# A change to a kernel

A Trainium2 kernel in raw Bass. Each change is traced through the code before it is run; then its result is given, and at the end why.

## The inputs

From the reference program:

~~~python
kernel_name = 'mk_conv_seq_d2_conv_nhwc128_r4_c4fa64'
~~~

The reference program's inputs, by name, type and shape:

~~~text
x: float32 [1, 64, 64, 32]
L0_conv_tm_ln_in_w: float32 [2, 32]
L0_conv_tm_ln_in_b: float32 [2, 32]
L0_conv_tm_ap_w: float32 [2, 32, 32]
L0_conv_tm_ap_b: float32 [2, 32]
L0_conv_tm_ag_w: float32 [2, 32, 32]
L0_conv_tm_ag_b: float32 [2, 32]
L0_conv_tm_bp_w: float32 [2, 32, 32]
L0_conv_tm_bp_b: float32 [2, 32]
L0_conv_tm_bg_w: float32 [2, 32, 32]
L0_conv_tm_bg_b: float32 [2, 32]
L0_conv_tm_g_w: float32 [2, 32, 32]
L0_conv_tm_g_b: float32 [2, 32]
L0_conv_tm_lnout_w: float32 [2, 32]
L0_conv_tm_lnout_b: float32 [2, 32]
L0_conv_tm_zo_w: float32 [2, 32, 32]
L0_conv_tm_zo_b: float32 [2, 32]
L0_conv_ta_ln_w: float32 [2, 32]
L0_conv_ta_ln_b: float32 [2, 32]
L0_conv_ta_q_w: float32 [2, 32, 128]
L0_conv_ta_k_w: float32 [2, 32, 128]
L0_conv_ta_v_w: float32 [2, 32, 128]
L0_conv_ta_b_w: float32 [2, 32, 4]
L0_conv_ta_g_w: float32 [2, 32, 128]
L0_conv_ta_g_b: float32 [2, 128]
L0_conv_ta_o_w: float32 [2, 128, 32]
L0_conv_ta_o_b: float32 [2, 32]
L0_conv_pt_ln_w: float32 [32]
L0_conv_pt_ln_b: float32 [32]
L0_conv_pt_1_w: float32 [32, 128]
L0_conv_pt_1_b: float32 [128]
L0_conv_pt_2_w: float32 [128, 32]
L0_conv_pt_2_b: float32 [32]
L1_conv_w1: float32 [32, 8]
L1_conv_b1: float32 [8]
L1_conv_gamma: float32 [8]
L1_conv_beta: float32 [8]
L1_conv_mean: float32 [8]
L1_conv_var: float32 [8]
L1_conv_w2: float32 [8, 200]
L1_conv_b2: float32 [200]
~~~

## The kernel

This version passes the check below. Parts that the changes do not touch are left out, as marked.

~~~python
from contextlib import ExitStack
import concourse.bass as bass
from concourse import mybir
ALU = mybir.AluOpType
ACT = mybir.ActivationFunctionType
F32 = mybir.dt.float32
F32R = mybir.dt.float32r
AX_X = mybir.AxisListType.X
N = 64
C = 32
GB = 128 // C
RB = N // GB
F = RB * N
HALF = F // 2
HB = RB // 2
H = 4
CH = C // 2
TAPS = 25
KS = 5
PAD = KS // 2
G8 = 8
PW = N + 2 * PAD
PH = RB + 2 * PAD
VEC = {}
for _s in range(2):
    for _n in ("lnin_w", "lnin_b", "lnout_w", "lnout_b", "zb"):
        VEC[f"tm{_s}_{_n}"] = len(VEC)
    for _n in ("ln_w", "ln_b", "ob"):
        VEC[f"ta{_s}_{_n}"] = len(VEC)
for _n in ("pt_w", "pt_b", "pt_b1", "pt_b2", "bn_b1", "bn_gamma", "bn_beta", "bn_mean", "bn_var",
           "tm0_gb", "tm1_gb", "ta0_gb", "ta1_gb",
           "eps5", "eps5x16", "eps3", "mask_g0", "mask_g1", "lo_z", "lo_w", "lo_q", "lo_pair", "lo_row"):
    VEC[_n] = len(VEC)
VEC["b2"] = len(VEC)
NVEC = VEC["b2"] + TAPS
TAW = 2 * 128 + GB * H + C
CONST = ("ident", "center", "mean", "bdscale", "pair")
def build_program(nc, z_rows, z_cols, vecs, consts, selrow, tm_w, tm_rows, ta_w, ta_qk, pt_w, inv_w1, inv_w2, out):
    with ExitStack() as ctx:
        def sb(name, cols, dt=F32, parts=128):
            return ctx.enter_context(nc.sbuf_tensor(name, [parts, cols], dt))
        signals = {}
        NORMS = ("tm0_ln", "tm0_lng", "tm0_lno", "tm1_ln", "tm1_lno", "ta0_ln", "ta1_ln", "pt_ln")
        RAISES = {"abproj": 8, "abtanh": 8, "ab": 8, "t": 4, "tB_act": 1, "tB_dve": 1, "bhi": 1, "braw": 32, "bias_hop": 16,
                  "yproj": 8, "y_act": 4, "y_dve": 4, "fill": 16, "fill_act": 16, "opened": 8, "xhi": 1, "xlo": 1, "xstacked": 16 * GB * 4}
        RAISES.update({k: 16 for k in ("scores", "max", "shifted", "exp", "sum", "rinv", "probs", "ptrans", "PT", "av", "avout", "og")})
        def shared(name):
            for norm in NORMS:
                if name.startswith(norm + "_"):
                    return "ln_" + name[len(norm) + 1:], 2 * NORMS.index(norm)
            for kind in ("tm", "ta"):
                if name[:2] == kind and name[2] in "01" and name[3] == "_":
                    return kind + name[3:], int(name[2]) * RAISES.get(name[4:], 2)
            return name, 0
        def sig(name):
            name = shared(name)[0]
            if name not in signals:
                signals[name] = ctx.enter_context(nc.semaphore(name))
            return signals[name]
        def at(name, count):
            return shared(name)[1] + count
        psum = ctx.enter_context(nc.psum_tensor("psum", [128, 8 * HALF], F32))
        bank = [psum[:, i * HALF:(i + 1) * HALF] for i in range(8)]
        z0R = sb("z0R", F)
        z0T = sb("z0T", F)
        vec = sb("vec", NVEC)
        cst = sb("cst", 128 * len(CONST))
        selraw = sb("selraw", 128, parts=2)
        tmw = sb("tmw", 2 * 768)
        taw = sb("taw", 2 * TAW)
        ptw = sb("ptw", 160)
        ivw1 = sb("ivw1", 128)
        def V(name):
            return vec[:, VEC[name]:VEC[name] + 1]
        def K(name):
            i = CONST.index(name)
            return cst[:, 128 * i:128 * i + 128]
        halfgb = sb("halfgb", 4)
        selr = sb("selr", 128, F32R, parts=2)
        rows = sb("rows", 2 * 512, F32R, parts=2)
        pairr = sb("pairr", 128, F32R)
        wyh = sb("wyh", 2 * H * 128)
        wohalf = sb("wohalf", 2 * C)
        wvg = sb("wvg", 2 * 256, F32R)
        bnscale = sb("bnscale", 4)
        w2s = sb("w2s", TAPS * 128, F32R)
        xstack = sb("xstack", GB * F, F32R)
        Y = sb("Y", H * F)
        xbd = sb("xbd", RB * 128)
        vals = sb("vals", 8 * HALF)
        gth = sb("gth", GB * F)
        og = sb("og", GB * F)
        braw = sb("braw", H * N)
        bhi = sb("bhi", H * N, F32R)
        bst = sb("bst", 2 * H * N, F32R)
        mx = sb("mx", 16 * 8)
        rsum = sb("rsum", 16 * 8)
        rinv = sb("rinv", 16 * 8)
        NE = 4
        soft = sb("soft", 8 * HALF)
        E_ = [soft[:, i * HALF:(i + 1) * HALF] for i in range(NE)]
        PN = [soft[:, i * HALF:(i + 1) * HALF] for i in (4, 5)]
        PT = [soft[:, i * HALF:(i + 1) * HALF] for i in (6, 7)]
        lnroom = sb("lnroom", 4 * F)
        sq, logv, rstd, xn = [[room[:, i * F:(i + 1) * F] for room in (lnroom, Y)] for i in range(4)]
        x = sb("x", F)
        y = sb("y", F)
        gate = sb("gate", F)
        gateR = sb("gateR", F)
        th = sb("th", F)
        xg = gateR
        xhi, xlo = th[:, :].bitcast(F32R), gateR[:, :].bitcast(F32R)
        wvghi = xstack[:, 0:512]
        abth = soft[:, 4 * HALF:5 * HALF]
        ab = xbd
        tP = og[0:64, 0:2 * F]
        tB = og[:, 2 * F:3 * F]
        upd = og[:, 3 * F:4 * F]
        brow = y[0:16, :]
        avout = [y[:, i * 256:(i + 1) * 256] for i in range(2)]
        z1T = sb("z1T", F)
        z1R = sb("z1R", F)
        z2R = sb("z2R", F)
        z2T, z4T, z3T = z0R, z0T, z1R
        perm = [vals[:, 0:F], vals[:, F:2 * F], gate]
        arrive = [vals[:, 2 * F:3 * F], vals[:, 3 * F:4 * F], z1T]
        qk = soft[0:32, 0:2 * 2 * H * 128]
        rowraw = gate[0:2, :]
        rowhi = th[0:2, :].bitcast(F32R)
        ivw2raw = gth[:, 0:TAPS * 128]
        w2hi = Y[:, 0:TAPS * 128].bitcast(F32R)
        hid = [og[:, i * HALF:(i + 1) * HALF] for i in range(4)]
        xpad = soft[:, 0:PH * PW]
        zr = og[:, 2 * F:3 * F]
        zhi = og[:, 3 * F:4 * F].bitcast(F32R)
        zst = sb("zst", F, F32R)
        NPROD, NSUM = 8, 4
        prod = [gth[:, i * F:(i + 1) * F] for i in range(4)] + [vals[:, i * F:(i + 1) * F] for i in range(4)]
        psums = [lnroom[:, i * F:(i + 1) * F] for i in range(NSUM)]
        res = Y[:, 0:F]
        hop = [nc.dram_tensor(f"hop{i}", (128, F), F32, kind="Internal").ap() for i in range(3)]
        bias_hop = [nc.dram_tensor(f"bias_hop{i}", (GB * H, F), F32, kind="Internal").ap() for i in range(2)]
        def half(buf, ch):
            return buf[:, ch * HALF:(ch + 1) * HALF]
        def raw_cols(ap):
            return ap.rearrange("p (n r g) -> p n g r", n=HB, g=GB)
        def sorted_cols(ap):
            return ap.rearrange("p (n g r) -> p n g r", n=HB, g=GB)
        xpad_v = xpad[:, :].rearrange("p (a b) -> p a b", b=PW)
        def window(ch, dr, dn):
            r0 = PAD + HB * ch + dr
            return xpad_v[:, r0:r0 + HB, PAD + dn:PAD + dn + N]
        def rows8(ap):
            return ap.rearrange("p (a b) -> p a b", b=N)
        TILES = 16
        LAG_P, LAG_A = 3, 4
        def tile_of(t):
            return t // 8, 2 * (t % 8)
        YBANKS = ((2, 3, 6, 7), (0, 1, 4, 5))
        FILL_STEPS = ((), (), (), ("v0", "g0"), ("v1", "g2"), ("v2",), ("v3", "g1"), ("v4", "g3"), ("v5",),
                      ("v6", "g4"), ("v7", "g6"), ("g5",), ("g7",))
        OUT_STEPS = {13: (0, 8), 16: (1, 12), TILES + LAG_A: (2, TILES)}
        FILL = [k for step in FILL_STEPS for k in step]
        def filled(kind):
            return FILL.index(kind) + 1
        def opened(kind):
            return [k for k in FILL if k[0] == "g"].index(kind) + 1
        TAP_ORDER = sorted(range(TAPS), key=lambda p: (p % KS != PAD, p))
        PAIRS = 11
        SUMS = [(2 * i, 2 * i + 1) for i in range(PAIRS)] + [(i,) for i in range(2 * PAIRS, TAPS)]
        def kern_banks(i):
            return psum[:, (2 + 2 * (i % 3)) * HALF:(4 + 2 * (i % 3)) * HALF]
        WARM_START, WARM_LN, WARM_HOP, WARM_HEAD, WARM_TAIL = 6, 5, 2, 2, 1
        LN = {
            "tm0_ln": (z0R, x, 0, (0, 1), (2, 3), "tm0_lnin", "eps5"),
            "tm0_lng": (z0T, xg, 1, (0, 1), (2, 3), "tm0_lnin", "eps5"),
            "tm0_lno": (tB, y, 0, (0, 1), (4, 5), "tm0_lnout", "eps5x16"),
            "tm1_ln": (z1T, x, 0, (0, 1), (2, 3), "tm1_lnin", "eps5"),
            "tm1_lno": (tB, y, 0, (0, 1), (4, 5), "tm1_lnout", "eps5x16"),
            "ta0_ln": (z2R, x, 0, (0, 1), (2, 3), "ta0_ln", "eps5"),
            "ta1_ln": (z3T, x, 0, (0, 1), (2, 3), "ta1_ln", "eps5"),
            "pt_ln": (z4T, x, 0, (0, 1), (2, 3), "pt", "eps5"),
        }
        block = ctx.enter_context(nc.Block())
        @block.sync
        def _(sp):
            sp.dma_start(z0R[:, :], z_rows).then_inc(sig("in_z0R"), 16)
            sp.dma_start(cst[:, :], consts).then_inc(sig("in_const"), 16)
            sp.dma_start(vec[:, :], vecs).then_inc(sig("in_vec"), 16)
            sp.dma_start(tmw[:, :], tm_w).then_inc(sig("in_tmw"), 16)
            sp.dma_start(z0T[:, :], z_cols).then_inc(sig("in_z0T"), 16)
            def relayout(i, name):
                sp.wait_ge(sig(f"{name}_permuted"), at(f"{name}_permuted", 1))
                sp.dma_start(hop[i][:, :], perm[i][:, :]).then_inc(sig(f"{name}_hop"), 16)
                sp.wait_ge(sig(f"{name}_hop"), at(f"{name}_hop", 16))
                for g in range(GB):
                    sp.dma_start(arrive[i][g * C:(g + 1) * C, :].rearrange("c (s f) -> c s f", s=GB),
                                 hop[i][:, g * RB * RB:(g + 1) * RB * RB].rearrange("(s c) f -> c s f", s=GB),
                                 ).then_inc(sig(f"{name}_arrived"), 16)
            relayout(0, "z1")
            relayout(1, "gate1")
            relayout(2, "z2")
            def stack(st, parts):
                for part in parts:
                    src, ready = (xhi, "xhi") if part < 2 else (xlo, "xlo")
                    sp.wait_ge(sig(f"{st}_{ready}"), at(f"{st}_{ready}", 1))
                    for g in range(GB):
                        sp.dma_start(xstack[part * C:(part + 1) * C, g * F:(g + 1) * F].bitcast(F32),
                                     src[g * C:(g + 1) * C, :].bitcast(F32)).then_inc(sig(f"{st}_xstacked"), 16)
            def attention(st, s):
                sp.wait_ge(sig(f"{st}_brow"), at(f"{st}_brow", 2))
                sp.dma_start(bias_hop[s][:, :], brow).then_inc(sig(f"{st}_bias_hop"), 16)
                stack(st, (0,))
                sp.wait_ge(sig(f"{st}_bias_hop"), at(f"{st}_bias_hop", 16))
                for part in range(2):
                    sp.dma_start(braw[part * N:(part + 1) * N, :].rearrange("q (h k) -> q h k", h=H),
                                 bias_hop[s].rearrange("(h g) (r k) -> (g r) h k", h=H, k=N)).then_inc(sig(f"{st}_braw"), 16)
                stack(st, (1, 2, 3))
            attention("ta0", 0)
            attention("ta1", 1)
            sp.wait_ge(sig("pt_z"), at("pt_z", 2))
            sp.dma_start(xpad_v[C:128, 0:PAD, :], xpad_v[0:128 - C, RB:RB + PAD, :]).then_inc(sig("halo"), 16)
            sp.dma_start(xpad_v[0:128 - C, PAD + RB:PH, :], xpad_v[C:128, PAD:2 * PAD, :]).then_inc(sig("halo"), 16)
            for ch in range(2):
                sp.wait_ge(sig("inv_result"), at("inv_result", ch + 1))
                sp.dma_start(out[:, ch * HALF:(ch + 1) * HALF], half(res, ch)).then_inc(sig("stored"), 16)
            sp.wait_ge(sig("stored"), at("stored", 32))
        @block.gpsimd
        def _(pool):
            pool.dma_start(selraw[:, :], selrow).then_inc(sig("in_rows"), 16)
            pool.dma_start(rowraw[:, :], tm_rows).then_inc(sig("in_rows"), 16)
            pool.dma_start(qk[:, :], ta_qk).then_inc(sig("in_qk"), 16)
            pool.dma_start(taw[:, :], ta_w).then_inc(sig("in_taw"), 16)
            pool.dma_start(ptw[:, :], pt_w).then_inc(sig("in_ptw"), 16)
            pool.dma_start(ivw1[:, :], inv_w1).then_inc(sig("in_ivw1"), 16)
            pool.dma_start(ivw2raw, inv_w2).then_inc(sig("in_ivw2"), 16)
            def permute(i, name, src, ready):
                pool.wait_ge(sig(ready), at(ready, 2))
                pool.tensor_copy(perm[i][:, :].rearrange("p (g n r) -> p r g n", g=GB, n=RB),
                                 src[:, :].rearrange("p (r g n) -> p r g n", g=GB, n=RB)).then_inc(sig(f"{name}_permuted"), 1)
            def settle(i, name, dst):
                pool.wait_ge(sig(f"{name}_arrived"), at(f"{name}_arrived", 16 * GB))
                pool.tensor_copy(dst[:, :].rearrange("p (r s n) -> p r s n", s=GB, n=RB),
                                 arrive[i][:, :].rearrange("p (s r n) -> p r s n", s=GB, n=RB)).then_inc(sig(f"{name}_settled"), 1)
            permute(0, "z1", z1T, "tm0_z")
            permute(1, "gate1", gate, "tm1_gate")
            settle(0, "z1", z1R)
            settle(1, "gate1", gateR)
            def attention(st):
                for t in range(TILES + LAG_A):
                    if t < TILES:
                        pool.wait_ge(sig(f"{st}_rinv"), at(f"{st}_rinv", t + 1))
                        if t >= 2:
                            pool.wait_ge(sig(f"{st}_ptrans"), at(f"{st}_ptrans", t - 1))
                        pool.tensor_tensor(
                            PN[t % 2][:, :].rearrange("p (a k) -> p a k", k=N),
                            E_[t % NE][:, :].rearrange("p (a k) -> p a k", k=N),
                            rinv[:, 8 * t:8 * t + 8].unsqueeze(2).broadcast_to([128, 8, N]), ALU.mult,
                        ).then_inc(sig(f"{st}_probs"), 1)
                    if t >= LAG_A:
                        u = t - LAG_A
                        gp, r = tile_of(u)
                        pos = slice(r * N, (r + 2) * N)
                        pair = slice(2 * gp, 2 * gp + 2)
                        pool.wait_ge(sig(f"{st}_opened"), at(f"{st}_opened", opened(f"g{2 * (2 * gp + 1) + r // HB}")))
                        pool.wait_ge(sig(f"{st}_avout"), at(f"{st}_avout", u + 1))
                        pool.tensor_tensor(
                            og[:, :].rearrange("p (g f) -> p g f", g=GB)[:, pair, pos],
                            gth[:, :].rearrange("p (g f) -> p g f", g=GB)[:, pair, pos],
                            avout[u % 2][:, :].rearrange("p (g f) -> p g f", g=2), ALU.mult).then_inc(sig(f"{st}_og"), 1)
            permute(2, "z2", z2R, "tm1_z")
            settle(2, "z2", z2T)
            attention("ta0")
            attention("ta1")
            pool.wait_ge(sig("ta1_probs"), at("ta1_probs", TILES))
            pool.memset(xpad[:, :], 0.0).then_inc(sig("xpad_zero"), 1)
            for i in range(PAIRS):
                pool.wait_ge(sig("inv_prod"), 2 * i + 2)
                if i >= NSUM:
                    pool.wait_ge(sig("inv_acc"), i - NSUM + 1)
                pool.tensor_tensor(psums[i % NSUM], prod[2 * i % NPROD], prod[(2 * i + 1) % NPROD], ALU.add).then_inc(sig("inv_sum"), 1)
        @block.scalar
        def _(act):
            def layer_norm(name, then_tanh=True):
                src, dst, sset, cb, vb, w, eps = LN[name]
                nc.scalar.preload_act_table_set("natural_log_exp_and_others")
                for ch in range(2):
                    act.wait_ge(sig(f"{name}_centered"), at(f"{name}_centered", ch + 1))
                    nc.scalar.activation(half(sq[sset], ch), bank[cb[ch]][:, :], ACT.Square).then_inc(sig(f"{name}_sq"), 1)
                for ch in range(2):
                    act.wait_ge(sig(f"{name}_var"), at(f"{name}_var", ch + 1))
                    nc.scalar.activation(half(logv[sset], ch), bank[vb[ch]][:, :], ACT.Ln, bias=V(eps)).then_inc(sig(f"{name}_logv"), 1)
                for ch in range(2):
                    act.wait_ge(sig(f"{name}_logv"), at(f"{name}_logv", ch + 1))
# ... lines 295 to 301 left out
            def ab_tanh(st):
                for u in range(8):
                    act.wait_ge(sig(f"{st}_abproj"), at(f"{st}_abproj", u + 1))
                    if u >= 2:
                        act.wait_ge(sig(f"{st}_ab"), at(f"{st}_ab", u - 1))
                    nc.scalar.activation(
                        abth[:, (u % 2) * 256:(u % 2) * 256 + 256].rearrange("p (g k) -> p g k", g=GB),
                        bank[4 + u % 4].rearrange("p (g k) -> p g k", g=GB)[:, :, 2 * C:4 * C],
                        ACT.Tanh, scale=0.5).then_inc(sig(f"{st}_abtanh"), 1)
# ... lines 311 to 330 left out
            def attention(st, s):
# ... lines 332 to 341 left out
                def fill(kind):
                    n = int(kind[1])
                    act.wait_ge(sig(f"{st}_fill"), at(f"{st}_fill", filled(kind)))
                    src = bank[6 + FILL.index(kind) % 2]
                    if kind[0] == "g":
                        op = nc.scalar.activation(gth[:, n * HALF:(n + 1) * HALF], src, ACT.Tanh,
                                                  bias=halfgb[:, 2 + s:3 + s], scale=0.5)
                    else:
                        op = nc.scalar.activation(vals[:, n * HALF:(n + 1) * HALF], src, ACT.Copy)
                    op.then_inc(sig(f"{st}_fill_act"), 1)
                for t in range(TILES + LAG_A):
                    if t < TILES:
                        act.wait_ge(sig(f"{st}_shifted"), at(f"{st}_shifted", t + 1))
                        nc.scalar.activation(E_[t % NE], E_[t % NE], ACT.Exp).then_inc(sig(f"{st}_exp"), 1)
                    if t >= LAG_A:
                        u = t - LAG_A
                        act.wait_ge(sig(f"{st}_av"), at(f"{st}_av", u + 1))
                        if u >= 2:
                            act.wait_ge(sig(f"{st}_og"), at(f"{st}_og", u - 1))
                        nc.scalar.activation(
                            avout[u % 2][:, :].rearrange("p (g a q) -> p a g q", g=2, a=2),
                            psum[:, 4 * HALF:6 * HALF].rearrange("p (a f) -> p a f", a=2)[:, :, 0:128].rearrange("p a (g q) -> p a g q", g=2),
                            ACT.Copy).then_inc(sig(f"{st}_avout"), 1)
                    if t < len(FILL_STEPS):
                        for kind in FILL_STEPS[t]:
                            fill(kind)
                    if LAG_P <= t < TILES + LAG_P:
                        u = t - LAG_P
                        act.wait_ge(sig(f"{st}_ptrans"), at(f"{st}_ptrans", u + 1))
                        if u >= 2:
# ... lines 372 to 386 left out
            for ch in range(2):
                act.wait_ge(sig("inv_acc"), len(SUMS))
                nc.scalar.activation(half(res, ch), bank[ch][:, :], ACT.Copy).then_inc(sig("inv_result"), 1)
        @block.vector
        def _(dve):
            def layer_norm(name):
                src, dst, sset, cb, vb, w, eps = LN[name]
                for ch in range(2):
                    dve.wait_ge(sig(f"{name}_rstd"), at(f"{name}_rstd", ch + 1))
                    nc.vector.tensor_tensor(half(xn[sset], ch), bank[cb[ch]][:, :], half(rstd[sset], ch),
                                            ALU.mult).then_inc(sig(f"{name}_xn"), 1)
                    dve.wait_ge(sig(f"{name}_xn"), at(f"{name}_xn", ch + 1))
                    nc.vector.tensor_scalar(half(dst, ch), half(xn[sset], ch), V(w + "_w"), V(w + "_b"),
                                            ALU.mult, ALU.add).then_inc(sig(f"{name}_x"), 1)
# ... lines 401 to 418 left out
            def involution_weights():
                dve.wait_ge(sig("in_ivw2"), at("in_ivw2", 16))
                nc.vector.tensor_copy(w2hi, ivw2raw).then_inc(sig("w2_hi"), 1)
                dve.wait_ge(sig("w2_hi"), at("w2_hi", 1))
                nc.vector.scalar_tensor_tensor(w2s[:, :], w2hi.bitcast(F32), V("lo_w"), ivw2raw,
                                               ALU.mult, ALU.add).then_inc(sig("w2_ready"), 1)
# ... lines 425 to 444 left out
            def ab_product(st):
                for u in range(8):
                    dve.wait_ge(sig(f"{st}_abtanh"), at(f"{st}_abtanh", u + 1))
                    for i2 in range(2):
                        for ch in range(2):
                            src = slice(64 * i2, 64 * i2 + 64)
                            last = nc.vector.scalar_tensor_tensor(
                                ab[64 * ch:64 * ch + 64, (2 * u + i2) * 128:(2 * u + i2 + 1) * 128].rearrange("p (g k) -> p g k", g=GB),
                                abth[src, (u % 2) * 256:(u % 2) * 256 + 256].rearrange("p (g k) -> p g k", g=GB)[:, :, C * ch:C * ch + C], 1.0,
                                bank[4 + u % 4][src, :].rearrange("p (g k) -> p g k", g=GB)[:, :, C * ch:C * ch + C],
                                ALU.add, ALU.mult)
                    last.then_inc(sig(f"{st}_ab"), 1)
# ... lines 457 to 482 left out
            def attention(st, s, zres, znew, others, z_steps):
                layer_norm(f"{st}_ln")
                def residual(ch):
                    for name in others:
                        dve.wait_ge(sig(name), at(name, 1))
                    dve.wait_ge(sig(f"{st}_oproj"), at(f"{st}_oproj", ch + 1))
                    nc.vector.scalar_tensor_tensor(half(znew, ch), bank[6 + ch], V(f"{st}_ob"), half(zres, ch),
                                                   ALU.add, ALU.add).then_inc(sig(f"{st}_z"), 1)
# ... lines 491 to 505 left out
                for again in range(2):
                    nc.vector.scalar_tensor_tensor(bst[:, :].rearrange("p (h a k) -> p h a k", h=H, a=2)[:, :, again, :],
                                                   bhi[:, :].bitcast(F32).rearrange("p (h k) -> p h k", h=H), V("lo_pair"),
                                                   braw[:, :].rearrange("p (h k) -> p h k", h=H), ALU.mult, ALU.add).then_inc(sig(f"{st}_bst"), 1)
                for t in range(TILES + LAG_A):
                    if t < TILES:
                        sc = bank[t % 2].rearrange("p (a k) -> p a k", k=N)
                        dve.wait_ge(sig(f"{st}_scores"), at(f"{st}_scores", t + 1))
                        nc.vector.tensor_reduce(mx[:, 8 * t:8 * t + 8], sc, AX_X, ALU.max).then_inc(sig(f"{st}_max"), 1)
                        dve.wait_ge(sig(f"{st}_max"), at(f"{st}_max", t + 1))
                        if t >= NE:
                            dve.wait_ge(sig(f"{st}_probs"), at(f"{st}_probs", t - NE + 1))
                        nc.vector.tensor_tensor(E_[t % NE].rearrange("p (a k) -> p a k", k=N), sc,
                                                mx[:, 8 * t:8 * t + 8].unsqueeze(2).broadcast_to([128, 8, N]),
                                                ALU.subtract).then_inc(sig(f"{st}_shifted"), 1)
                    if 1 <= t <= TILES:
                        u = t - 1
                        dve.wait_ge(sig(f"{st}_exp"), at(f"{st}_exp", u + 1))
# ... lines 524 to 526 left out
                        nc.vector.reciprocal(rinv[:, 8 * u:8 * u + 8], rsum[:, 8 * u:8 * u + 8]).then_inc(sig(f"{st}_rinv"), 1)
                    for kind in FILL_STEPS[t - 1] if 1 <= t <= len(FILL_STEPS) else ():
                        if kind[0] == "g":
                            n = int(kind[1])
# ... lines 531 to 533 left out
                    for ch in range(2):
                        if t == z_steps[ch]:
                            residual(ch)
            attention("ta0", 0, z2T, z3T, ("z2_settled",), (TILES + LAG_A - 1, TILES + LAG_A - 1))
            attention("ta1", 1, z3T, z4T, (), (TILES + 1, TILES + LAG_A - 1))
            layer_norm("pt_ln")
            for n in range(1, 8, 2):
# ... lines 541 to 555 left out
            for i, p in enumerate(TAP_ORDER):
                if p % KS != PAD:
                    dve.wait_ge(sig("halo"), 32)
                elif i == 0:
                    dve.wait_ge(sig("pt_z"), 2)
                dve.wait_ge(sig("inv_kern"), i + 1)
# ... lines 562 to 570 left out
        def _(pe):
            mm = nc.tensor.matmul
            def keep_warm(b, n, operand=cst):
                for _ in range(n):
                    mm(bank[b][:, 0:256], operand[:, 0:128], operand[:, 0:256], start=True, stop=True, skip_group_check=True)
            def layer_norm(name, waits, warm=WARM_LN):
                src, dst, sset, cb, vb, w, eps = LN[name]
                for ch in range(2):
                    for who, count in waits[ch]:
                        pe.wait_ge(sig(who), at(who, count))
                    rhs, o = half(src, ch), bank[cb[ch]]
                    mm(o, K("center"), rhs, start=True, stop=True).then_inc(sig(f"{name}_centered"), 1)
                for ch in range(2):
                    pe.wait_ge(sig(f"{name}_sq"), at(f"{name}_sq", ch + 1))
                    mm(bank[vb[ch]][:, :], K("mean"), half(sq[sset], ch), start=True, stop=True).then_inc(sig(f"{name}_var"), 1)
                keep_warm(2 if vb[0] == 4 else 4, warm)
            pe.wait_ge(sig("blank"), at("blank", 1))
            keep_warm(4, WARM_START, sq[0])
            pe.wait_ge(sig("in_const"), at("in_const", 16))
            layer_norm("tm0_ln", ([("in_z0R", 16)], []))
# ... lines 591 to 595 left out
                last.then_inc(sig("qk_product"), 1)
            layer_norm("tm0_lng", ([("in_z0T", 16), ("tm0_ln_xn", 1), ("tm0_ln_logv", 2)], [("tm0_ln_xn", 2)]))
            def ab_projections(st, s):
                pe.wait_ge(sig("rows_ready"), at("rows_ready", 2))
                pe.wait_ge(sig("in_tmw"), at("in_tmw", 16))
                for u in range(8):
                    pe.wait_ge(sig(f"{st}_ln_x"), at(f"{st}_ln_x", 1 + u // 4))
                    if u >= 4:
                        pe.wait_ge(sig(f"{st}_ab"), at(f"{st}_ab", u - 3))
                    elif u >= 2 and s == 0:
                        pe.wait_ge(sig("wyh_ready"), at("wyh_ready", u - 1))
                    b = bank[4 + u % 4]
                    mm(b, selr[:, :], rows[:, s * 512:(s + 1) * 512], start=True, stop=False, skip_group_check=True)
                    mm(b, x[:, 2 * u * N:(2 * u + 2) * N], tmw[:, s * 768:s * 768 + 512], start=False, stop=True,
                       skip_group_check=True).then_inc(sig(f"{st}_abproj"), 1)
            def gate_projection(st, s, src, src_name, waits):
                for ch in range(2):
                    pe.wait_ge(sig(src_name), at(src_name, ch + 1))
                    for who, count in waits[ch]:
                        pe.wait_ge(sig(who), at(who, count))
                    mm(bank[ch][:, :], tmw[:, s * 768 + 512:s * 768 + 640], half(src, ch), start=True, stop=True).then_inc(sig(f"{st}_gproj"), 1)
            def triangle(st, lhs_kind):
                pe.wait_ge(sig(f"{st}_ab"), at(f"{st}_ab", 8))
                for c in range(C):
                    hf, cc = c // CH, c % CH
                    kept = ab[64 * hf:64 * hf + 64, :].rearrange("p (m k) -> p m k", k=C)
                    moved = ab[64 * hf:64 * hf + 64, :].rearrange("p (r g k) -> p g r k", g=GB, k=C)
                    last = mm(bank[4 + c // 8][0:64, (c % 8) * N:(c % 8 + 1) * N].rearrange("p (g r) -> p g r", g=GB),
                              kept[:, :, lhs_kind * CH + cc], moved[:, :, :, (1 - lhs_kind) * CH + cc], start=True, stop=True)
                    if c % 8 == 7:
                        last.then_inc(sig(f"{st}_t"), 1)
            def triangle_back(st, s):
                pe.wait_ge(sig(f"{st}_tP_act"), at(f"{st}_tP_act", 2))
                pe.wait_ge(sig(f"{st}_tP_dve"), at(f"{st}_tP_dve", 2))
                for n in range(RB):
                    last = nc.tensor.transpose(bank[2 + n // HB][:, (n % HB) * N:(n % HB + 1) * N],
                                               tP[:, n * 128:(n + 1) * 128], K("ident")[0:64, 0:64])
                    if n % HB == HB - 1:
                        last.then_inc(sig(f"{st}_ttr"), 1)
                layer_norm(f"{st}_lno", ([(f"{st}_tB_act", 1), (f"{st}_gtanh", 2)], [(f"{st}_tB_dve", 1)]))
                for ch in range(2):
                    pe.wait_ge(sig(f"{st}_lno_x"), at(f"{st}_lno_x", ch + 1))
                    mm(bank[6 + ch][:, :], tmw[:, s * 768 + 640:s * 768 + 768], half(y, ch), start=True, stop=True).then_inc(sig(f"{st}_zo"), 1)
            ab_projections("tm0", 0)
            gate_projection("tm0", 0, xg, "tm0_lng_x", ([("tm0_lng_xn", 1)], [("tm0_lng_xn", 2)]))
            triangle("tm0", 0)
            triangle_back("tm0", 0)
            layer_norm("tm1_ln", ([("tm0_z", 1), ("tm0_lno_xn", 1)], [("tm0_z", 2), ("tm0_lno_xn", 2)]))
            gate_projection("tm1", 1, x, "tm1_ln_x", ([("tm1_ln_xn", 1)], [("tm1_ln_xn", 2)]))
            ab_projections("tm1", 1)
            triangle("tm1", 1)
            triangle_back("tm1", 1)
            def attention(st, s, swap, ln_waits):
                w0 = s * TAW
                layer_norm(f"{st}_ln", ln_waits)
                pe.wait_ge(sig("in_taw"), at("in_taw", 16))
                for ch in range(2):
                    pe.wait_ge(sig(f"{st}_ln_x"), at(f"{st}_ln_x", ch + 1))
                    mm(bank[4 + ch][0:16, :], taw[:, w0 + 256:w0 + 272], half(x, ch), start=True, stop=True).then_inc(sig(f"{st}_bproj"), 1)
                for ch in range(2):
                    for h in range(H):
                        if ch == 1 and YBANKS[ch][h] >= 4:
                            pe.wait_ge(sig(f"{st}_brow"), at(f"{st}_brow", YBANKS[ch][h] - 3))
                        mm(bank[YBANKS[ch][h]], wyh[:, s * 512 + h * 128:s * 512 + (h + 1) * 128], half(x, ch),
                           start=True, stop=True).then_inc(sig(f"{st}_yproj"), 1)
                def fill(kind):
                    m, n = FILL.index(kind), int(kind[1])
                    if m >= 2:
                        pe.wait_ge(sig(f"{st}_fill_act"), at(f"{st}_fill_act", m - 1))
                    b = bank[6 + m % 2]
                    pe.wait_ge(sig("wvg_ready"), at("wvg_ready", 1))
                    pe.wait_ge(sig(f"{st}_xstacked"), at(f"{st}_xstacked", 16 * GB * 4))
                    if kind[0] == "v":
                        for g in range(GB):
                            x0 = g * F + 2 * n * N
                            last = mm(b[:, 128 * g:128 * g + 128], xstack[:, x0:x0 + 128], wvg[:, s * 256:s * 256 + 128],
                                      start=True, stop=True)
                    else:
                        last = mm(b, wvg[:, s * 256 + 128:s * 256 + 256], xstack[:, n * HALF:(n + 1) * HALF], start=True, stop=True)
                    last.then_inc(sig(f"{st}_fill"), 1)
                pe.wait_ge(sig(f"{st}_y_act"), at(f"{st}_y_act", 4))
                pe.wait_ge(sig(f"{st}_y_dve"), at(f"{st}_y_dve", 4))
                pe.wait_ge(sig(f"{st}_xbd"), at(f"{st}_xbd", 2))
                keep_warm(7, WARM_HOP)
                pe.wait_ge(sig(f"{st}_bst"), at(f"{st}_bst", 2))
                pe.wait_ge(sig("pair_ready"), at("pair_ready", 1))
                pe.wait_ge(sig(f"{st}_brow"), at(f"{st}_brow", 2))
                def out_projection(part, tiles):
                    pe.wait_ge(sig("wo_ready"), at("wo_ready", 2))
                    pe.wait_ge(sig(f"{st}_og"), at(f"{st}_og", tiles))
                    pe.wait_ge(sig(f"{st}_fill_act"), at(f"{st}_fill_act", len(FILL)))
                    gs = slice(0, 2) if part == 0 else slice(2, GB)
                    rs = (slice(0, RB), slice(0, HB), slice(HB, RB))[part]
                    for ch in range(2):
                        for b in range(GB):
                            o = bank[6 + ch][C * b:C * b + C, :]
                            if swap:
                                q = og[:, :].rearrange("p (g r q) -> p q g r", g=GB, r=RB)[:, b * RB + ch * HB:b * RB + (ch + 1) * HB, gs, rs]
                                o = o.rearrange("p (q g r) -> p q g r", g=GB, r=RB)[:, :, gs, rs]
                            elif gs.start <= b < gs.stop and rs.start <= ch * HB < rs.stop:
                                q = og[:, b * F + ch * HALF:b * F + (ch + 1) * HALF]
                            else:
                                continue
                            last = mm(o, wohalf[:, s * C:(s + 1) * C], q, start=True, stop=True, skip_group_check=True)
                        if part == (2 if swap else ch + 1):
                            last.then_inc(sig(f"{st}_oproj"), 1)
                for t in range(TILES + LAG_A):
                    if t < TILES:
                        gp, r0 = tile_of(t)
                        if t >= 2:
                            pe.wait_ge(sig(f"{st}_shifted"), at(f"{st}_shifted", t - 1))
                        b = bank[t % 2]
                        mm(b, pairr[:, :], bst[:, :], start=True, stop=False, skip_group_check=True)
                        for i2 in range(2):
                            r = r0 + i2
                            last = mm(b.rearrange("p (h a k) -> p h a k", h=H, a=2)[:, :, i2, :],
                                      xbd[64 * gp:64 * gp + 64, r * 128:(r + 1) * 128],
                                      Y[64 * gp:64 * gp + 64, :].rearrange("p (h f) -> p h f", h=H)[:, :, r * N:(r + 1) * N],
                                      start=False, stop=True, skip_group_check=True)
                        last.then_inc(sig(f"{st}_scores"), 1)
                    if t < LAG_P:
                        keep_warm(4, WARM_HEAD)
                    elif t >= TILES:
                        pe.wait_ge(sig(f"{st}_shifted"), at(f"{st}_shifted", TILES))
                        keep_warm(0, WARM_TAIL)
                    if t < len(FILL_STEPS):
                        for kind in FILL_STEPS[t]:
                            fill(kind)
                    if LAG_P <= t < TILES + LAG_P:
                        u = t - LAG_P
                        pe.wait_ge(sig(f"{st}_probs"), at(f"{st}_probs", u + 1))
                        if u >= 2:
                            pe.wait_ge(sig(f"{st}_PT"), at(f"{st}_PT", u - 1))
                        for k in range(4):
                            last = nc.tensor.transpose(bank[2 + u % 2][:, 128 * k:128 * k + 128],
                                                       PN[u % 2][:, 128 * k:128 * k + 128], K("ident"))
                        last.then_inc(sig(f"{st}_ptrans"), 1)
                    if t >= LAG_A:
                        u = t - LAG_A
                        gp, r0 = tile_of(u)
                        if t >= TILES:
                            keep_warm(0, WARM_TAIL)
                        pe.wait_ge(sig(f"{st}_PT"), at(f"{st}_PT", u + 1))
                        pe.wait_ge(sig(f"{st}_fill_act"), at(f"{st}_fill_act", filled(f"v{u % 8}")))
                        if u >= 1:
                            pe.wait_ge(sig(f"{st}_avout"), at(f"{st}_avout", u))
                        for i2 in range(2):
                            for g2 in range(2):
                                for h in range(H):
                                    v0 = ((u % 8) * GB + 2 * gp + g2) * 128 + h * C
                                    p0 = h * 128 + g2 * 64
                                    o0 = g2 * 64
                                    last = mm(bank[4 + i2][C * h:C * h + C, o0:o0 + 64], vals[64 * i2:64 * i2 + 64, v0:v0 + C],
                                              PT[u % 2][64 * i2:64 * i2 + 64, p0:p0 + 64], start=True, stop=True, skip_group_check=True)
                        last.then_inc(sig(f"{st}_av"), 1)
                    if t in OUT_STEPS:
                        out_projection(*OUT_STEPS[t])
                out_projection(*OUT_STEPS[TILES + LAG_A])
            attention("ta0", 0, True, ([("tm1_z", 1), ("tm1_lno_xn", 1)], [("tm1_z", 2), ("tm1_lno_xn", 2)]))
            attention("ta1", 1, False, ([("ta0_z", 1)], [("ta0_z", 2)]))
            layer_norm("pt_ln", ([("ta1_z", 1)], [("ta1_z", 2)]))
            pe.wait_ge(sig("in_ptw"), at("in_ptw", 16))
            pe.wait_ge(sig("pt_ln_xn"), at("pt_ln_xn", 2))
            for n in range(9):
                if n < 8:
                    ch, g = n // 4, n % 4
                    pe.wait_ge(sig("pt_ln_x"), at("pt_ln_x", ch + 1))
                    if n >= 4:
                        pe.wait_ge(sig("pt_hact"), at("pt_hact", (n - 4) // 2 + 1))
                        pe.wait_ge(sig("pt_hdve"), at("pt_hdve", (n - 3) // 2))
                    mm(bank[4 + n % 4][:, :], ptw[C * g:C * g + C, 0:128], half(x, ch)[C * g:C * g + C, :],
                       start=True, stop=True).then_inc(sig("pt_hproj"), 1)
                if n >= 1:
                    u = n - 1
                    ch, g = u // 4, u % 4
                    pe.wait_ge(sig("pt_hdve" if u % 2 else "pt_hact"), at("pt_hdve" if u % 2 else "pt_hact", u // 2 + 1))
                    mm(bank[ch][C * g:C * g + C, :], ptw[:, 128:160], hid[u % 4][:, :], start=True, stop=True,
                       skip_group_check=True).then_inc(sig("pt_hused"), 1)
            pe.wait_ge(sig("in_ivw1"), at("in_ivw1", 16))
            for ch in range(2):
                pe.wait_ge(sig("pt_z"), at("pt_z", ch + 1))
                mm(rows8(bank[2 + ch][:, :]), ivw1[:, :], window(ch, 0, 0), start=True, stop=True).then_inc(sig("inv_zproj"), 1)
            pe.wait_ge(sig("w2_ready"), at("w2_ready", 1))
            pe.wait_ge(sig("inv_zst"), 2)
            pe.wait_ge(sig("inv_zr"), 2)
            AHEAD = 3
            kern = 0
            for j, taps in enumerate(SUMS):
                while kern < min(TAPS, taps[-1] + 1 + AHEAD):
                    p = TAP_ORDER[kern]
                    if kern >= 3:
                        pe.wait_ge(sig("inv_prod"), kern - 2)
                    for ch in range(2):
                        last = mm(half(kern_banks(kern), ch), w2s[:, p * 128:(p + 1) * 128], half(zst, ch), start=True, stop=True)
                    last.then_inc(sig("inv_kern"), 1)
                    kern += 1
                if len(taps) == 2:
                    pe.wait_ge(sig("inv_sum"), j + 1)
                    term = psums[j % NSUM]
                else:
                    pe.wait_ge(sig("inv_prod"), taps[0] + 1)
                    term = prod[taps[0] % NPROD]
                for ch in range(2):
                    last = mm(bank[ch], K("ident"), half(term, ch), start=(j == 0), stop=(j == len(SUMS) - 1))
                last.then_inc(sig("inv_acc"), 1)
def kernel(**inputs):
    import numpy as np
    import concourse.bacc as bacc
    from concourse.bass_utils import run_bass_kernel_spmd
    a = {k.replace("L0_conv_", "").replace("L1_conv_", "inv_"): np.asarray(v) for k, v in inputs.items()}
    f4 = a["x"].dtype
    def blocked(m):
        return np.ascontiguousarray(m.reshape(GB, RB, N, C).transpose(0, 3, 1, 2).reshape(128, F))
    def diag(w):
        o = np.zeros((GB, C, GB, w.shape[1]), f4)
        for g in range(GB):
            o[g, :, g] = w
        return o.reshape(128, -1)
    def rep(v):
        return np.tile(v, (GB,) + (1,) * (v.ndim - 1))
    z = a["x"][0]
    vecs = np.zeros((128, NVEC), f4)
    def put(name, v):
        vecs[:, VEC[name]] = v
    def zparts(v):
        return np.tile(v, 128 // G8)
    p = np.arange(128)
    for s in range(2):
        put(f"tm{s}_lnin_w", rep(a["tm_ln_in_w"][s])); put(f"tm{s}_lnin_b", rep(a["tm_ln_in_b"][s]))
        put(f"tm{s}_lnout_w", rep(a["tm_lnout_w"][s])); put(f"tm{s}_lnout_b", rep(a["tm_lnout_b"][s]))
        put(f"tm{s}_zb", rep(a["tm_zo_b"][s])); put(f"tm{s}_gb", rep(a["tm_g_b"][s]))
        put(f"ta{s}_ln_w", rep(a["ta_ln_w"][s])); put(f"ta{s}_ln_b", rep(a["ta_ln_b"][s]))
        put(f"ta{s}_ob", rep(a["ta_o_b"][s])); put(f"ta{s}_gb", a["ta_g_b"][s])
    put("pt_w", rep(a["pt_ln_w"])); put("pt_b", rep(a["pt_ln_b"]))
    put("pt_b1", a["pt_1_b"]); put("pt_b2", rep(a["pt_2_b"]))
    for n, k in (("bn_b1", "inv_b1"), ("bn_gamma", "inv_gamma"), ("bn_beta", "inv_beta"), ("bn_mean", "inv_mean"), ("bn_var", "inv_var")):
        put(n, zparts(a[k]))
    put("eps5", 1e-5); put("eps5x16", 16e-5); put("eps3", 1e-3)
    put("mask_g0", (p // C) % 2 == 0); put("mask_g1", (p // C) % 2 == 1)
    put("lo_z", -1.0 * ((p // G8) % 4 >= 2))
    put("lo_w", -1.0 * ((p // G8) % 2 == 1))
    put("lo_q", -1.0 * ((p // C) % 2 == 1))
    put("lo_pair", -1.0 * (p >= N))
    put("lo_row", -1.0 * (p % 2 == 1))
    vecs[:, VEC["b2"]:VEC["b2"] + TAPS] = np.tile(a["inv_b2"].reshape(TAPS, G8).T, (128 // G8, 1))
    eye = np.eye(128, dtype=f4)
    mean = diag(np.full((C, C), 1.0 / C, f4))
    pair = (p[:, None] % N == p[None, :] % N).astype(f4)
    bdscale = diag(np.full((C, C), 1.0 / np.sqrt(C), f4))
    consts = np.concatenate([{"ident": eye, "center": eye - mean, "mean": mean, "bdscale": bdscale, "pair": pair}[k] for k in CONST], 1)
    selrow = np.ones((2, 128), f4)
    tm_w, tm_rows = [], []
    for s in range(2):
        def columns(w):
            halves = [w[k][..., CH * ch:CH * ch + CH] for kinds in (("ap", "bp"), ("ag", "bg")) for ch in range(2) for k in kinds]
            return np.concatenate(halves, -1)
        tm_w.append(diag(columns({k: a[f"tm_{k}_w"][s] for k in ("ap", "bp", "ag", "bg")})))
        tm_w += [diag(a["tm_g_w"][s]), diag(a["tm_zo_w"][s])]
        row = np.tile(columns({k: a[f"tm_{k}_b"][s] for k in ("ap", "bp", "ag", "bg")}), GB)
        tm_rows.append(np.stack([row, row]))
    ta_w, ta_qk = [], []
    for s in range(2):
# ... lines 858 to 860 left out
        for k in ("ta_k_w", "ta_q_w"):
            w = a[k][s].reshape(C, H, C).transpose(2, 1, 0)
            ta_qk.append(np.tile(w[:, :, None, :], (1, 1, GB, 1)).reshape(C, H * 128))
# ... lines 864 to 879 left out
    for name, v in arrays.items():
        arrays[name] = np.ascontiguousarray(v)
        args.append(nc.dram_tensor(name, v.shape, F32, kind="ExternalInput").ap())
    args.append(nc.dram_tensor("result", (128, F), F32, kind="ExternalOutput").ap())
# ... lines 884 to 887 left out
~~~

## The check

Each version is built for the chip and then run in the instruction-level simulator with its race detector on. The run must end, and the outputs must be finite and agree with the reference within bounds. A version can fail by a data race, a semaphore race, a deadlock, NaN or inf, wrong values, a read of memory that it has not written, or a refusal by the build. The simulator fills memory that was never written with NaN and refuses most reads of bytes that still belong to an earlier tile. The race detector takes semaphore waits and drains, with what follows from them, as order. Queue order serves between TensorE's matmuls and transposes, except in the row-tile case below; on another engine it does not order a compute instruction's write after an earlier compute instruction's read, whatever the distance. It also counts as data races, when nothing orders them, two engines on one PSUM bank and 32-partition quadrant, reads included; two matmuls from different row tiles of one tiling mode into one bank and quadrant; and two Pool instructions in which different Q7 cores both read or both write the same 16 partitions, the cores being counted from each operand's start partition. A wait on an engine's compute instruction covers its earlier compute instructions. Most reads of SBUF or PSUM bytes last written under another tensor's name are refused, padding included.

## Change 1, to the kernel above

~~~diff
--- before.py
+++ after.py
@@ -171,6 +171,7 @@
         def kern_banks(i):
             return psum[:, (2 + 2 * (i % 3)) * HALF:(4 + 2 * (i % 3)) * HALF]
         WARM_START, WARM_LN, WARM_HOP, WARM_HEAD, WARM_TAIL = 6, 5, 2, 2, 1
+        WARM_STEP = [1 if t in (3, 4, 5) or t >= TILES else 0 for t in range(TILES + LAG_P)]
         LN = {
             "tm0_ln": (z0R, x, 0, (0, 1), (2, 3), "tm0_lnin", "eps5"),
             "tm0_lng": (z0T, xg, 1, (0, 1), (2, 3), "tm0_lnin", "eps5"),
@@ -715,17 +716,15 @@
                         last.then_inc(sig(f"{st}_scores"), 1)
                     if t < LAG_P:
                         keep_warm(4, WARM_HEAD)
-                    elif t >= TILES:
-                        pe.wait_ge(sig(f"{st}_shifted"), at(f"{st}_shifted", TILES))
-                        keep_warm(0, WARM_TAIL)
                     if t < len(FILL_STEPS):
                         for kind in FILL_STEPS[t]:
                             fill(kind)
                     if LAG_P <= t < TILES + LAG_P:
                         u = t - LAG_P
-                        pe.wait_ge(sig(f"{st}_probs"), at(f"{st}_probs", u + 1))
                         if u >= 2:
                             pe.wait_ge(sig(f"{st}_PT"), at(f"{st}_PT", u - 1))
+                        keep_warm(2 + u % 2, WARM_STEP[t])
+                        pe.wait_ge(sig(f"{st}_probs"), at(f"{st}_probs", u + 1))
                         for k in range(4):
                             last = nc.tensor.transpose(bank[2 + u % 2][:, 128 * k:128 * k + 128],
                                                        PN[u % 2][:, 128 * k:128 * k + 128], K("ident"))
@@ -734,6 +733,7 @@
                         u = t - LAG_A
                         gp, r0 = tile_of(u)
                         if t >= TILES:
+                            pe.wait_ge(sig(f"{st}_shifted"), at(f"{st}_shifted", TILES))
                             keep_warm(0, WARM_TAIL)
                         pe.wait_ge(sig(f"{st}_PT"), at(f"{st}_PT", u + 1))
                         pe.wait_ge(sig(f"{st}_fill_act"), at(f"{st}_fill_act", filled(f"v{u % 8}")))
~~~

### Trace

1. Hunks, in order.
   - Hunk 1 adds `WARM_STEP`, a 19-entry list holding 1 for t = 3, 4, 5, 16, 17, 18 and 0 otherwise.
   - Hunk 2, in PE `attention`, removes the `shifted` wait and `keep_warm(0, WARM_TAIL)` that stood before the fills. It moves the `probs` wait after the `PT` wait and puts `keep_warm(2 + u % 2, WARM_STEP[t])` between them, touching PSUM banks 2 and 3.
   - Hunk 3 adds the `shifted` wait before the remaining `keep_warm(0, WARM_TAIL)` in the `t >= LAG_A` branch.
   - No semaphore gains an increment, and no buffer is added.

2. Does the list build and index correctly? `TILES = 16` and `LAG_P, LAG_A = 3, 4` stand above it, so the names exist. The length is 16 + 3 = 19. It is read only under `LAG_P <= t < TILES + LAG_P`, so t runs from 3 to 18 and index 18 is the last entry. With count 0, `range(0)` emits nothing.

3. Is the new matmul legal? It writes `bank[b][:, 0:256]`, 1 KiB in one 2 KiB bank, from `cst[:, 0:128]` and `cst[:, 0:256]`. All are fp32 on 128 partitions, and `cst` has 640 columns. PE waited `in_const` before its first layer norm, and nothing printed writes `cst` again. The form matches the calls on banks 4 and 7.

4. First trips: t = 3, u = 0, bank 2; t = 4, u = 1, bank 3. No `PT` wait applies, and the `probs` wait now comes later. Can an old reader still be in these banks? Their last writers were the Y projections, `YBANKS` ch 0 heads 0 and 1. Before the loop PE waits `{st}_y_act` for 4 and `{st}_y_dve` for 4, all eight evacuations by `RAISES`. The evacuation lines are left out, but these counts are the full totals. Layer norm variances also used banks 2 and 3; their `Ln` reads precede `rstd`, `xn` and `ln_x`, and PE waits `ln_x` for both halves before projecting. Both first trips are ordered without `probs`.

5. Trip t = 5, u = 2, bank 2: `PT` is awaited at u - 1 = 1, which is tile 0's copy out of bank 2, and only then comes the warm matmul. Tile 1's copy may still read bank 3, a different bank. At t = 16, u = 13, bank 3: the wait is `PT` 12, covering tile 11, the last user of bank 3. At t = 18, u = 15, the wait is 14, covering tile 13. The copy lines themselves are partly left out, but the same count guarded the transposes into these banks. The warm write falls after that guard.

6. Could the warm product survive into P transposed? The four transposes write columns 0:128 through 384:512, so they cover all 512 columns including the warm 256. PE writes land in issue order by the Trainium skill's PSUM page. An fp32 transpose sets written-bits just as matmuls do, so the bank already carried set bits from Y projections or previous transposes. The warm matmul uses `start=True, stop=True` and leaves no open sum. `ptrans` is raised only after the transposes, so ACT cannot read early. Both kinds of instruction use the full 128-row array, so no row-tile clash arises.

7. What did the removed block guard? It guarded bank 0 against DVE's `max` and `subtract` on scores. At t = 16 to 18 the section between its old place and the av branch now touches only banks 2 and 3; `FILL_STEPS` has 13 steps, so no fill runs there. The remaining bank 0 writer at t = 16..19 follows the new wait for `shifted` 16. DVE waits `max` before the subtract, and the subtract's signal covers earlier reads. Bank 0 stays ordered.

8. Can the waits form a cycle? `PT` u - 1 and `probs` u + 1 were both needed before the transposes, and the warm matmul produces no signal. At t = 16, `shifted` 16 needs scores 16, already issued at t = 15, and `probs` 12. Pool's `probs` 12 needs `ptrans` 10 and earlier `og` counts up to 7, all from earlier PE trips. The wait is later than it was, hence weaker.

9. Shared semaphores between `ta0` and `ta1`: `shifted` 16 is still awaited in the same attention call before `ta1` begins. Offsets by `at` are unchanged.

10. Weighing: the riskiest new access is the warm write to banks 2 and 3 before `probs`. It closes on `y_act`/`y_dve` for u = 0, 1 and on `pe.wait_ge(sig(f"{st}_PT"), at(f"{st}_PT", u - 1))` afterward. The moved bank 0 guard closes on `shifted` at `TILES`. The forecast is a pass.

Verdict before the run: it passes the check (chance of passing: 95 in 100).

### Result

The version passed the check.

## Why change 1 passed

A near version failed with a data race:

~~~text
PsumBankConflict: PSUM bank conflict (core 0): Activation READ(psum) and the earlier PE WRITE(psum) both use PSUM bank 6, partitions 0-31, and nothing orders them: the earlier instruction is PE instruction #249 and engine Activation is only synchronized with PE instructions through #240.
Prior Instruction I-1950 :  PE Matmult out=[dt.float32@psum_set+3072:[[4096, 128], [1, 256]]] in=[dt.float32@cst_set:[[640, 128], [1, 256]], dt.float32@cst_set:[[640, 128], [1, 128]]] start_tensor_calc=True stop_tensor_calc=True tile_size=(128, 128) tile_position=(0, 0) 
[cut]
~~~

From that version to this one:

~~~diff
--- before.py
+++ after.py
@@ -172,4 +172,5 @@
             return psum[:, (2 + 2 * (i % 3)) * HALF:(4 + 2 * (i % 3)) * HALF]
         WARM_START, WARM_LN, WARM_HOP, WARM_HEAD, WARM_TAIL = 6, 5, 2, 2, 1
+        WARM_STEP = [1 if t in (3, 4, 5) or t >= TILES else 0 for t in range(TILES + LAG_P)]
         LN = {
             "tm0_ln": (z0R, x, 0, (0, 1), (2, 3), "tm0_lnin", "eps5"),
@@ -714,11 +715,6 @@
                                       start=False, stop=True, skip_group_check=True)
                         last.then_inc(sig(f"{st}_scores"), 1)
-                    if t < LAG_A:
+                    if t < LAG_P:
                         keep_warm(4, WARM_HEAD)
-                    elif t < LAG_A + 2:
-                        keep_warm(6 + sum(map(len, FILL_STEPS[:t])) % 2, 1)
-                    elif t >= TILES:
-                        pe.wait_ge(sig(f"{st}_shifted"), at(f"{st}_shifted", TILES))
-                        keep_warm(0, WARM_TAIL)
                     if t < len(FILL_STEPS):
                         for kind in FILL_STEPS[t]:
@@ -726,7 +722,8 @@
                     if LAG_P <= t < TILES + LAG_P:
                         u = t - LAG_P
-                        pe.wait_ge(sig(f"{st}_probs"), at(f"{st}_probs", u + 1))
                         if u >= 2:
                             pe.wait_ge(sig(f"{st}_PT"), at(f"{st}_PT", u - 1))
+                        keep_warm(2 + u % 2, WARM_STEP[t])
+                        pe.wait_ge(sig(f"{st}_probs"), at(f"{st}_probs", u + 1))
                         for k in range(4):
                             last = nc.tensor.transpose(bank[2 + u % 2][:, 128 * k:128 * k + 128],
@@ -737,4 +734,5 @@
                         gp, r0 = tile_of(u)
                         if t >= TILES:
+                            pe.wait_ge(sig(f"{st}_shifted"), at(f"{st}_shifted", TILES))
                             keep_warm(0, WARM_TAIL)
                         pe.wait_ge(sig(f"{st}_PT"), at(f"{st}_PT", u + 1))
~~~

The riskiest place is the new `keep_warm(2 + u % 2, WARM_STEP[t])`. It writes a bank that ACT or DVE may still be reading. For u = 2, 13, 14 and 15 it follows `pe.wait_ge(sig(f"{st}_PT"), at(f"{st}_PT", u - 1))`. That count covers tile u - 2, the last user of the same bank. For u = 0 and 1 the full waits on `y_act` and `y_dve` (4 each) come before the loop.

The near version had no such guard. At t = 4 and t = 5 the fills issued before number 2 and 4, so `keep_warm(6 + sum(map(len, FILL_STEPS[:t])) % 2, 1)` wrote bank 6 both times. It stood ahead of `fill(kind)`, whose `fill_act` wait of m - 1 (1 for m = 2, 3 for m = 4) protects that bank.

The message gives a cst-by-cst matmul into bank 6 and an Activation read synchronized only through PE #240, against #249. The message does not name the read's line, but the count fits ACT's evacuation of fill `v0`. If #240 is the last matmul of `v0`, then `g0` is #241, the four transposes of tile 0 are #242 to #245, the three score matmuls of t = 4 are #246 to #248, and the warm matmul of t = 4 is #249.

The deciding rule is that two engines on one PSUM bank and quadrant need an order. It comes from the check and the message, and the Trainium skill's PSUM page agrees.

The trace in hindsight. The forecast was right. Steps 4 and 5 decided it, by placing each warm write after the evacuation of the bank's last user. Recounted: t = 16 gives u = 13, bank 3, `PT` 12, covering tile 11; t = 18 gives `PT` 14, covering tile 13; `probs` 12 needs `ptrans` 10 and `og` 7. Steps 4 and 5 rested partly on left-out lines, the Y evacuations and the copies that raise `PT`. The pass settles for the checker that those signals cover the reads of banks 2 and 3, and that the later `shifted` wait still protects bank 0 without a cycle. Chip behaviour was not run.

To carry over. When a filler matmul is added to a PSUM bank in rotation, check that it stands after the wait that frees that bank from its last reader, not merely before the real matmul that carries that wait.
